# Rescheduling the attention tail (projection, norm, softmax denominators, token scatter) and software-pipelining the final layer norm of the expert phase

A Trainium2 kernel in raw Bass, reviewed for correctness before it was run.

## The reference

~~~python
import numpy as np
import jax
import jax.numpy as jnp
def _softmax(x, axis=-1):
    return jax.nn.softmax(x, axis=axis)
def _gelu(x):
    return jax.nn.gelu(x, approximate=True)
def _silu(x):
    return jax.nn.silu(x)
def _sigmoid(x):
    return jax.nn.sigmoid(x)
def _layernorm(x, axis=-1, eps=1e-05):
    m = jnp.mean(x, axis=axis, keepdims=True)
    v = jnp.var(x, axis=axis, keepdims=True)
    return (x - m) / jnp.sqrt(v + eps)
def _scatter_add(tgt, idx, src, axis=0):
    return tgt.at[idx].add(src)
def _segment_sum(src, seg, n):
    return jax.ops.segment_sum(src, seg, n)
kernel_name = 'mk_seq_postln_d1_jaxref_r4_5e6651'
def setup_inputs(seed: int=0):
    np.random.seed(seed)
    _w = jnp.asarray
    def _L0_attn_setup():
        import math
        import jax, jax.numpy as jnp
        import numpy as np
        B, S, DIM, HEADS = (1, 512, 256, 16)
        HEAD_DIM = DIM // HEADS
        key = jax.random.key(seed)
        ks = jax.random.split(key, 6)
        scale = DIM ** (-0.5)
        x = jax.random.normal(ks[0], (B, S, DIM), jnp.float32)
        wq = jax.random.normal(ks[1], (DIM, DIM), jnp.float32) * scale
        wk = jax.random.normal(ks[2], (DIM, DIM), jnp.float32) * scale
        wv = jax.random.normal(ks[3], (DIM, DIM), jnp.float32) * scale
        wo = jax.random.normal(ks[4], (DIM, DIM), jnp.float32) * scale
        pope_bias = -jax.random.uniform(ks[5], (HEADS, HEAD_DIM), jnp.float32) * 3.0
        return {'x': x, 'wq': wq, 'wk': wk, 'wv': wv, 'wo': wo, 'pope_bias': pope_bias}
    _L0_attn_in = _L0_attn_setup()
    def _L0_ffn_setup():
        import math
        import jax, jax.numpy as jnp
        import numpy as np
        D_MODEL = 256
        D_HIDDEN = 1024
        N_EXPERTS = 8
        TOP_K = 2
        CAPACITY_FACTOR = 1.25
        key = jax.random.key(seed)
        ks = jax.random.split(key, 8)
        s = 0.02
        x = jax.random.normal(ks[0], (4, 512, D_MODEL), dtype=jnp.float32)
        router_w = jax.random.normal(ks[1], (D_MODEL, N_EXPERTS), dtype=jnp.float32) * s
        router_b = jnp.zeros((N_EXPERTS,), dtype=jnp.float32)
        w1 = jax.random.normal(ks[2], (N_EXPERTS, D_MODEL, D_HIDDEN), dtype=jnp.float32) * s
        b1 = jnp.zeros((N_EXPERTS, D_HIDDEN), dtype=jnp.float32)
        w2 = jax.random.normal(ks[3], (N_EXPERTS, D_HIDDEN, D_MODEL), dtype=jnp.float32) * s
        b2 = jnp.zeros((N_EXPERTS, D_MODEL), dtype=jnp.float32)
        return {'x': x, 'router_w': router_w, 'router_b': router_b, 'w1': w1, 'b1': b1, 'w2': w2, 'b2': b2}
    _L0_ffn_in = _L0_ffn_setup()
    _d = {'L0_attn_x': _L0_attn_in['x'], 'L0_attn_wq': _L0_attn_in['wq'], 'L0_attn_wk': _L0_attn_in['wk'], 'L0_attn_wv': _L0_attn_in['wv'], 'L0_attn_wo': _L0_attn_in['wo'], 'L0_attn_pope_bias': _L0_attn_in['pope_bias'], 'L0_ffn_router_w': _L0_ffn_in['router_w'], 'L0_ffn_router_b': _L0_ffn_in['router_b'], 'L0_ffn_w1': _L0_ffn_in['w1'], 'L0_ffn_b1': _L0_ffn_in['b1'], 'L0_ffn_w2': _L0_ffn_in['w2'], 'L0_ffn_b2': _L0_ffn_in['b2']}
    _x0 = _d['L0_attn_x']
    _d['L0_attn_x'] = jax.random.normal(jax.random.fold_in(jax.random.key(seed), 1), (4, 1024, 256), dtype=_x0.dtype)
    del _x0
    return _d
def reference(L0_attn_x, L0_attn_wq, L0_attn_wk, L0_attn_wv, L0_attn_wo, L0_attn_pope_bias, L0_ffn_router_w, L0_ffn_router_b, L0_ffn_w1, L0_ffn_b1, L0_ffn_w2, L0_ffn_b2):
    def _L0_attn_ref(x, wq, wk, wv, wo, pope_bias):
        import math
        import jax, jax.numpy as jnp
        import numpy as np
        B, S, DIM, HEADS = (1, 512, 256, 16)
        HEAD_DIM = DIM // HEADS
        B_, S_, C = x.shape
        H = HEADS
        D = C // H
        q = jnp.einsum('bsc,oc->bso', x, wq).reshape(B_, S_, H, D).transpose(0, 2, 1, 3)
        k = jnp.einsum('bsc,oc->bso', x, wk).reshape(B_, S_, H, D).transpose(0, 2, 1, 3)
        v = jnp.einsum('bsc,oc->bso', x, wv).reshape(B_, S_, H, D).transpose(0, 2, 1, 3)
        inv_freqs = 10000.0 ** (-(jnp.arange(D, dtype=jnp.float32) / D))
        pos = jnp.arange(S_, dtype=jnp.float32)
        freqs = pos[:, None] * inv_freqs[None, :]
        bias = jnp.clip(pope_bias, -2.0 * math.pi, 0.0)
        freqs_with_bias = freqs[None, :, :] + bias[:, None, :]
        q_mag = jax.nn.softplus(q)
        k_mag = jax.nn.softplus(k)
        qp = freqs[None, None, :, :]
        kp = freqs_with_bias[None, :, :, :]
        q_embed = jnp.stack([q_mag * jnp.cos(qp), q_mag * jnp.sin(qp)], axis=-1).reshape(B_, H, S_, 2 * D)
        k_embed = jnp.stack([k_mag * jnp.cos(kp), k_mag * jnp.sin(kp)], axis=-1).reshape(B_, H, S_, 2 * D)
        scores = jnp.einsum('bhsd,bhtd->bhst', q_embed, k_embed) / D ** 0.5
        attn = jax.nn.softmax(scores, axis=-1)
        out = jnp.einsum('bhst,bhtd->bhsd', attn, v)
        out = out.transpose(0, 2, 1, 3).reshape(B_, S_, C)
        return jnp.einsum('bsc,oc->bso', out, wo)
    def _L0_ffn_ref(x, router_w, router_b, w1, b1, w2, b2):
        import math
        import jax, jax.numpy as jnp
        import numpy as np
        D_MODEL = 256
        D_HIDDEN = 1024
        N_EXPERTS = 8
        TOP_K = 2
        CAPACITY_FACTOR = 1.25
        B, T, D = x.shape
        N = B * T
        E = N_EXPERTS
        capacity = max(1, math.ceil(N / E * CAPACITY_FACTOR))
        x_flat = x.reshape(N, D)
        logits = x_flat.astype(jnp.float32) @ router_w + router_b
        gates = jax.nn.softmax(logits, axis=-1)
        _, topk_idx = jax.lax.top_k(gates, TOP_K)
        expert_mask = jax.nn.one_hot(topk_idx, E, dtype=jnp.int32).sum(1)
        pos = jnp.cumsum(expert_mask, axis=0) - 1
        expert_mask = expert_mask * (pos < capacity)
        valid = expert_mask > 0
        pos_c = jnp.where(valid, pos, capacity)
        e_idx = jnp.broadcast_to(jnp.arange(E), (N, E))
        dispatched = x_flat[:, None, :] * valid[:, :, None].astype(x.dtype)
        buf = jnp.zeros((E, capacity + 1, D), x.dtype).at[e_idx.ravel(), pos_c.ravel()].add(dispatched.reshape(N * E, D))
        buf = buf[:, :capacity]
        h = jax.nn.gelu(jnp.einsum('ecd,edh->ech', buf, w1) + b1[:, None, :], approximate=False)
        out = jnp.einsum('ech,ehd->ecd', h, w2) + b2[:, None, :]
        pos_g = jnp.minimum(pos_c, capacity - 1)
        gathered = out[e_idx, pos_g]
        weights = (gates * valid).astype(x.dtype)
        y = jnp.einsum('ned,ne->nd', gathered, weights)
        return y.reshape(B, T, D)
    x = L0_attn_x
    x = _layernorm(x + _L0_attn_ref(x, L0_attn_wq, L0_attn_wk, L0_attn_wv, L0_attn_wo, L0_attn_pope_bias), axis=-1)
    x = _layernorm(x + _L0_ffn_ref(x, L0_ffn_router_w, L0_ffn_router_b, L0_ffn_w1, L0_ffn_b1, L0_ffn_w2, L0_ffn_b2), axis=-1)
    return x
_drawn_inputs = setup_inputs
def setup_inputs(seed=0):
    import zlib
    import numpy as np
    out = dict(_drawn_inputs(seed))
    spreads = {'L0_ffn_router_b': (0.0, 0.473), 'L0_ffn_b1': (0.0, 0.8), 'L0_ffn_b2': (0.0, 0.4)}
    factors = {}
    for name, (base, spread) in spreads.items():
        noise = np.random.default_rng([zlib.crc32(name.encode()), seed]).standard_normal(out[name].shape)
        drawn = base * np.exp(spread * noise) if base else spread * noise
        out[name] = jnp.asarray(drawn.astype(out[name].dtype))
    for name, factor in factors.items():
        out[name] = (out[name] * factor).astype(out[name].dtype)
    return out
~~~

## The kernel before

This version passed the check below.

Parts that the change does not touch are left out, as marked.

~~~python
from contextlib import ExitStack
import concourse.bass as bass
from concourse import mybir
F32 = mybir.dt.float32
F32R = mybir.dt.float32r
BF16 = mybir.dt.bfloat16
I32 = mybir.dt.int32
ALU = mybir.AluOpType
ACT = mybir.ActivationFunctionType
AX = mybir.AxisListType
P = 128
BATCH, SEQ, DIM, HEADS = 4, 1024, 256, 16
HD = DIM // HEADS
EXPERTS, HIDDEN = 8, 1024
TOKENS = BATCH * SEQ
CAP = -(-TOKENS * 5 // (EXPERTS * 4))
SLOTS = EXPERTS * CAP
EPS = 1e-5
PI = 3.1415927410125732
KC = DIM // P
TB = SEQ // P
GH = 4
GROUPS = HEADS // GH
HALF = SEQ // 2
STEPS = 2 * TB
NG = BATCH * GROUPS
NSTEP = NG * STEPS
ROWS = 3 * 2 * HD
BOUND = 60.0
ST = CAP // P
HK = HIDDEN // P
CH = CAP // 2
GATES = DIM
TOKEN = DIM + EXPERTS
WIDE = TOKEN + 1
OOB = 2 * SLOTS
def misc_schedule():
# ... lines 38 to 45 left out
    for grp in range(0, NG - 2, 2):
        c, s0 = grp // 2 + 1, STEPS * grp
        for i in range(4):
            put(s0 + (2, 5, 10, 13)[i], ("qk", c, i))
            put(s0 + (5, 9, 14, 17)[i], ("norms", c, i))
        put(s0 + 18, ("count", c))
        if grp % GROUPS == 2:
            for i in range(4):
                put(s0 + STEPS + (4, 7, 12, 15)[i], ("v", grp // GROUPS + 1, i))
    for u, (b, t0, t1) in enumerate(UNITS):
        s0, t, tiles = STEPS * GROUPS * (b + 1), TAIL[u], range(t0 // 2, t1 // 2)
        for n, i in enumerate(tiles):
            put(s0 + t["project"][n], ("project", u, i))
        for n, i in enumerate(tiles):
            put(s0 + t["turn"][n], ("turn", u, i))
        for n, i in enumerate(tiles):
            put(s0 + t["router"][n], ("router", u, i))
        put(s0 + t["place"], ("place", u))
    return at
UNITS = [(b, 0, TB) for b in range(BATCH - 1)] + [(BATCH - 1, 0, TB // 2), (BATCH - 1, TB // 2, TB)]
TAIL = [dict(project=(8, 9, 11, 12), rstd=14, norm=15, turn=(19, 21, 23, 26), router=(20, 22, 25, 28),
             exp=29, top=30, place=31)] * (BATCH - 1) + [
    dict(project=(-1, 0), rstd=1, norm=1, turn=(2, 3), router=(3, 4), exp=5, top=6, place=8),
    dict(project=(5, 6), rstd=7, norm=7, turn=(9, 10), router=(10, 11), exp=12, top=12, place=13)]
def build(nc, x_d, xT_d, wq_d, wk_d, wv_d, wo_d, bias_d, wr_d, br_d, w1_d, b1_d, w2_d, b2_d,
          trig_d, ident_d, tri_d, blocks_d, rev_d, base_d, blank_d, number_d, tile_d, out):
    jobs = misc_schedule()
    first, last = min(jobs), NSTEP + TAIL[-1]["place"] + 1
    number, n = {}, 0
    for s in range(first, last + 1):
        for job in jobs.get(s, ()):
            number[job] = n
            n += 1
    split_d = nc.dram_tensor("split_scratch", (2, BATCH, 2, HEADS, 2 * HD, SEQ), F32).ap()
    disp_d = nc.dram_tensor("dispatched", (SLOTS, WIDE), F32).ap()
    sum_d = nc.dram_tensor("sum_scratch", (TOKENS + CAP, DIM), F32).ap()
    with ExitStack() as both:
        sb2 = lambda name, shape, dt=F32: both.enter_context(nc.sbuf_tensor(name, shape, dt))
        ident = sb2("ident", [P, P])
        area_k = sb2("area_k", [P, KC * 2 * SEQ])
        area_q = sb2("area_q", [P, GH, SEQ], F32R)
        area_s = sb2("area_s", [P, 2 * 2 * 2 * HALF], F32R)
        areas = (area_k, area_q, area_s)
        attention(nc, jobs, number, first, last, x_d, xT_d, wq_d, wk_d, wv_d, wo_d, bias_d, wr_d,
# ... lines 90 to 99 left out
def attention(nc, jobs, number, first, last, x_d, xT_d, wq_d, wk_d, wv_d, wo_d, bias_d, wr_d, br_d,
              trig_d, ident_d, tri_d, blocks_d, rev_d, base_d, blank_d, number_d, w1_d, w2_d,
              split_d, disp_d, sum_d, ident, areas):
    with ExitStack() as ctx:
        sb = lambda name, shape, dt=F32: ctx.enter_context(nc.sbuf_tensor(name, shape, dt))
        sem = lambda name: ctx.enter_context(nc.semaphore(name))
# ... lines 106 to 138 left out
        NPB, NSB = 4, 3
# ... lines 140 to 157 left out
        spsum = [ctx.enter_context(nc.psum_tensor(f"spsum{i}", [P, 2, HALF], F32)) for i in range(NSB)]
        opsum = ctx.enter_context(nc.psum_tensor("opsum", [P, HALF], F32))
        misc = ctx.enter_context(nc.psum_tensor("misc", [P, HALF], F32))
# ... lines 161 to 177 left out
        s_ofree, s_norm, s_aT = sem("s_ofree"), sem("s_onorm"), sem("s_aT")
        s_var, s_rstd, s_x1 = sem("s_var"), sem("s_rstd"), sem("s_x1")
        s_logit, s_gexp, s_mask, s_idx = sem("s_logit"), sem("s_gexp"), sem("s_mask"), sem("s_idx")
        s_scat, s_x1d = sem("s_scat"), sem("s_x1d")
        g_full, g_free, g_row = sem("s_gen_full"), sem("s_gen_free"), sem("s_gen_row")
        GEN = 2 * GH * TB
        NCONST = 9
        block = ctx.enter_context(nc.Block())
        early = sum(len(jobs.get(s, ())) for s in range(first, 0))
        late = sum(len(jobs.get(s, ())) for s in range(first, NSTEP + 1))
        banks = [misc, *(b[:, 0, :] for b in spsum)]
        def bank(job):
            n = number[job]
            if n < early:
                return banks[n % len(banks)]
            return banks[(n - late) % len(banks)] if n >= late else misc
        def jobs_at(s):
            return jobs.get(s, ())
        def sums_at(s):
            if s == NSTEP:
                return 2 * NG - 1
            return (s - 2) // TB - 1 if TB <= s - 2 < NSTEP and (s - 2) % TB == 0 else None
        def tail_at(s, what):
            for u, (b, _, _) in enumerate(UNITS):
                if s == STEPS * GROUPS * (b + 1) + TAIL[u][what]:
                    return u
            return None
        def stored(eng, c, i):
            if c:
                eng.wait_ge(s_store[i], 32 * c)
            else:
                eng.wait_ge(s_first[i], 32)
        def store(eng, c, i):
            b, ct, qk, half = c // KC, c % KC, i % 2, i // 2
            u = 4 * c + i
            eng.wait_ge(s_hi, u + 1)
            eng.wait_ge(s_split, u + 1)
            for part in range(2):
                eng.dma_start(split_d[qk, b, part, 8 * ct:8 * ct + 8, :, HALF * half:HALF * (half + 1)]
                              .rearrange("h (d t) n -> (h d) t n", t=2),
                              split[u % 2][:, part].bitcast(F32)
                              ).then_inc(s_store[i] if c else s_first[i], 16)
        @block.sync
        def _(sp):
            sp.dma_start(ang[:, 0, :], bias_d).then_inc(s_bias, 16)
            sp.dma_start(wqkv[:, 0], wq_d).then_inc(s_wqk, 16)
            sp.dma_start(xT, xT_d[0]).then_inc(s_xT, 16)
# ... lines 225 to 238 left out
            def fill(grp):
# ... lines 240 to 242 left out
                if grp >= 2:
                    sp.wait_ge(s_score, 2 * STEPS * (grp - 1))
                for qk, stack, terms in ((0, qst, (0, 0, 1)), (1, kst, (0, 1, 0))):
                    for r, part in enumerate(terms):
# ... lines 247 to 258 left out
                with sp.Else():
                    sp.sem_inc(g_row, 16)
            def gather_heads(blk):
                b, g, qh = blk // (2 * GROUPS), blk // 2 % GROUPS, blk % 2
                sp.wait_ge(s_norm, blk + 1)
                if b and blk % (2 * GROUPS) == 0:
                    sp.wait_ge(s_full, number["project", b - 1, 3] + 1)
                for j in range(GH):
                    r = (g % 2) * GH * HD + HD * j
                    sp.dma_start(aT[r:r + HD, g // 2, HALF * qh:HALF * (qh + 1)],
                                 onorm[32 * j:32 * j + HD, :]).then_inc(s_aT, 16)
            for i in range(4):
                store(sp, 0, i)
# ... lines 272 to 294 left out
        def _(pool):
# ... lines 296 to 306 left out
            def split_rest(c, i):
                u = 4 * c + i
                pool.wait_ge(s_raw, u + 1)
                if u:
                    pool.wait_ge(s_full, number["norms", (u - 1) // 4, (u - 1) % 4] + 1)
                pool.tensor_tensor(square[:], raw[:], raw[:], ALU.mult).then_inc(s_square, 1)
                pool.wait_ge(s_hi, u + 1)
                pool.tensor_tensor(split[u % 2][:, 1], emb[:], split[u % 2][:, 0].bitcast(F32),
                                   ALU.subtract).then_inc(s_split, 1)
                if c:
                    store(pool, c, i)
            def scatter(u):
                b, t0, t1 = UNITS[u]
                pool.wait_ge(s_x1, u + 1)
                pool.dma_start(sum_d[b * SEQ + P * t0:b * SEQ + P * t1].rearrange("(t p) d -> p t d", p=P),
                               res[:, t0:t1, 0:DIM]).then_inc(s_x1d, 16)
                pool.wait_ge(s_idx, u + 1)
                pool.wait_ge(s_zero, 32)
                for t in range(t0, t1):
                    for k in range(2):
                        pool.indirect_dma_start(
                            disp_d, bass.IndirectOffsetOnAxis(ap=scatter_idx[:, k, t:t + 1], axis=0),
                            res[:, t, :], None, bounds_check=SLOTS - 1,
                            oob_is_err=False).then_inc(s_scat, 16)
            def normalise(blk):
                pool.wait_ge(s_sums, blk + 1)
                if blk:
                    pool.wait_ge(s_aT, 16 * GH * blk)
                pool.tensor_tensor(onorm[:], oraw[:], oden[:], ALU.mult).then_inc(s_norm, 1)
            def weight_remainders():
                for n, (raw_w, parts_w) in enumerate(((raw1, w1s), (raw2, w2s))):
                    pool.wait_ge(s_whi, n + 1)
                    pool.tensor_tensor(parts_w[:, 1], raw_w, parts_w[:, 0].bitcast(F32), ALU.subtract)
            for s in range(first, last + 1):
                for job in jobs_at(s - 2):
                    if job[0] == "qk":
                        split_rest(*job[1:])
                if s == 4:
                    clear_slots()
                if s == NSTEP + 1:
                    weight_remainders()
                if (blk := sums_at(s)) is not None:
                    normalise(blk)
                for job in jobs_at(s):
                    if job[0] == "place":
                        scatter(job[1])
            pool.wait_ge(s_scat, 16 * 2 * TB * BATCH)
            pool.wait_ge(s_x1d, 16 * len(UNITS))
        @block.scalar
        def _(act):
            done = [0]
            def chained(ins):
                done[0] += 1
                ins.then_inc(s_actchain, 1)
                act.wait_ge(s_actchain, done[0])
            act.wait_ge(s_angle, 1)
            act.activation(ang[:, 3:5, :], ang[:, 1:3, :], ACT.Sin).then_inc(s_sin, 1)
            act.preload_act_table_set("natural_log_exp_and_others")
            def softplus(u):
                act.wait_ge(s_abs, u + 1)
                chained(act.activation(soft[:], soft[:], ACT.Exp))
                act.activation(soft[:], soft[:], ACT.Ln, bias=1.0).then_inc(s_soft, 1)
            def rstd_guess(u):
                _, t0, t1 = UNITS[u]
                act.wait_ge(s_var, u + 1)
                chained(act.activation(lnt[:, 1, t0:t1], lnt[:, 0, t0:t1], ACT.Ln))
                act.activation(lnt[:, 2, t0:t1], lnt[:, 1, t0:t1], ACT.Exp, scale=-0.5).then_inc(s_rstd, 1)
            def weight_halves():
                act.wait_ge(s_w0, 32)
                for i in range(4):
                    stored(act, NG // 2 - 1, i)
                act.copy(w1s[:, 0], raw1).then_inc(s_whi, 1)
                act.wait_ge(s_score, 2 * STEPS * (NG - 1))
                act.copy(w2s[:, 0], raw2).then_inc(s_whi, 1)
            def gates_exp(u):
                _, t0, t1 = UNITS[u]
                act.wait_ge(s_logit, u + 1)
                act.activation(rt[:, 1, t0:t1], rt[:, 1, t0:t1], ACT.Exp).then_inc(s_gexp, 1)
            for s in range(first, last + 1):
                if 0 <= s < NSTEP:
                    for u in (2 * s, 2 * s + 1):
# ... lines 388 to 390 left out
                        act.activation(prob[u % NPB][:], spsum[u % NSB][:].rearrange("p a n -> p (a n)"),
                                       ACT.Exp, scale=HD ** -0.5).then_inc(s_exp, 1)
                for job in jobs_at(s - 1):
                    if job[0] == "qk":
# ... lines 395 to 402 left out
        def _(pe):
# ... lines 404 to 411 left out
            def run(job):
# ... lines 413 to 438 left out
                elif kind == "project":
                    b, _, t1 = UNITS[c]
                    pe.wait_ge(s_aT, 16 * GH * (2 * GROUPS * (b + 1) - (t1 < TB)))
                    pe.wait_ge(s_const, 16 * NCONST)
                    for t in range(2):
# ... lines 444 to 447 left out
                elif kind == "turn":
                    pe.wait_ge(s_x1, c + 1)
                    for t in range(2):
                        for k in range(KC):
                            ins = pe.transpose(misc[:, P * (KC * t + k):P * (KC * t + k + 1)],
                                               res[:, 2 * i + t, P * k:P * (k + 1)], ident[:])
                elif kind == "router":
                    pe.wait_ge(s_free, number["turn", c, i] + 1)
                    for t in range(2):
                        for k in range(KC):
# ... lines 458 to 536 left out
        def _(dve):
# ... lines 538 to 542 left out
            counts = {}
            def tell(ins, s):
                counts[s.name] = counts.get(s.name, 0) + 1
                ins.then_inc(s, 1)
                dve.wait_ge(s, counts[s.name])
            link(dve.memset(ones_col[:], 1.0))
            link(dve.memset(opsum[:], 0.0))
            dve.wait_ge(s_bias, 16)
            link(dve.tensor_scalar(ang[:, 1, :], ang[:, 0, :], -2 * PI, 0.0, ALU.max, ALU.min))
            link(dve.tensor_scalar(ang[:, 1, :], ang[:, 1, :], PI, None, ALU.add))
# ... lines 553 to 590 left out
            def read_out(job):
# ... lines 592 to 631 left out
                elif kind == "router":
                    tell(dve.tensor_tensor(
                        rt[:, 0, 2 * i:2 * i + 2, :],
                        misc[:, 0:2 * EXPERTS].rearrange("p (t e) -> p t e", e=EXPERTS),
                        br[:].unsqueeze(1).to_broadcast((P, 2, EXPERTS)), ALU.add), s_free)
                    b, t0, t1 = UNITS[c]
                    if 2 * i + 2 == t1:
                        link(dve.tensor_reduce(rs[:, 0, t0:t1], rt[:, 0, t0:t1], AX.X, ALU.max))
                        tell(dve.tensor_tensor(rt[:, 1, t0:t1], rt[:, 0, t0:t1],
                                               wide(rs[:, 0, t0:t1], t1 - t0), ALU.subtract), s_logit)
                elif kind == "place":
                    _, t0, t1 = UNITS[c]
                    tell(dve.tensor_copy(rt[:, 6, t0:t1].rearrange("p t e -> p (t e)"),
                                         misc[:, 0:(t1 - t0) * EXPERTS]), s_free)
                    slots(c)
            def tell_flag():
                tell(dve.memset(top2[:, 0:1], 0.0), s_flag)
            def wide(a, n):
                return a.unsqueeze(2).to_broadcast((P, n, EXPERTS))
            def norm(u):
                _, t0, t1 = UNITS[u]
                dve.wait_ge(s_rstd, u + 1)
                newton(dve, link, lnt[:, :, t0:t1])
                for t in range(t0, t1):
                    ins = dve.tensor_scalar(res[:, t, 0:DIM], res[:, t, 0:DIM], mv[:, t, 0:1],
                                            lnt[:, 4, t:t + 1], ALU.subtract, ALU.mult)
                    if t < t1 - 1:
                        link(ins)
                tell(ins, s_x1)
            def top_two(u):
                b, t0, t1 = UNITS[u]
                T, n = slice(t0, t1), t1 - t0
                dve.wait_ge(s_gexp, u + 1)
                link(dve.tensor_reduce(rs[:, 1, T], rt[:, 1, T], AX.X, ALU.add))
                link(dve.reciprocal(rs[:, 2, T], rs[:, 1, T]))
                link(dve.tensor_tensor(rt[:, 2, T], rt[:, 1, T], wide(rs[:, 2, T], n), ALU.mult))
                link(dve.tensor_copy(res[:, T, GATES:GATES + EXPERTS], rt[:, 2, T]))
                link(dve.tensor_copy(res[:, T, TOKEN], token_no[:, TB * b + t0:TB * b + t1]))
                for k in range(2):
                    g, pick = rt[:, 2 + k, T], rt[:, 4 + k, T]
                    link(dve.tensor_reduce(rs[:, 3 + k, T], g, AX.X, ALU.max))
                    link(dve.tensor_tensor(rt[:, 7, T], g, wide(rs[:, 3 + k, T], n), ALU.is_equal))
                    link(dve.tensor_tensor(rt[:, 7, T], rt[:, 7, T], rev[:, T], ALU.mult))
                    link(dve.tensor_reduce(rs[:, 5, T], rt[:, 7, T], AX.X, ALU.max))
                    link(dve.tensor_tensor(pick, rt[:, 7, T], wide(rs[:, 5, T], n), ALU.is_equal))
# ... lines 677 to 682 left out
            def slots(u):
                b, t0, t1 = UNITS[u]
                T = slice(t0, t1)
# ... lines 686 to 691 left out
                for k in range(2):
                    link(dve.tensor_tensor(rt[:, 10, T], rt[:, 4 + k, T], rt[:, 8, T], ALU.mult))
                    link(dve.tensor_reduce(rs[:, 7, T], rt[:, 10, T], AX.X, ALU.add))
                    link(dve.tensor_tensor(rt[:, 11, T], rt[:, 10, T], rt[:, 9, T], ALU.mult))
                    link(dve.tensor_reduce(rs[:, 8, T], rt[:, 11, T], AX.X, ALU.add))
                    link(dve.tensor_scalar(rs[:, 9, T], rs[:, 7, T], -float(OOB), float(OOB),
                                           ALU.mult, ALU.add))
                    if k == 0 and t0 == 0 and b:
                        dve.wait_ge(s_scat, 16 * 2 * TB * b)
                    ins = dve.tensor_tensor(scatter_idx[:, k, T], rs[:, 8, T], rs[:, 9, T], ALU.add)
                    if k == 0:
                        link(ins)
                tell(ins, s_idx)
            def read_outputs(blk):
                dve.wait_ge(s_pv, TB * (blk + 1))
                if blk:
                    dve.wait_ge(s_norm, blk)
                tell(dve.tensor_copy(oraw[:], opsum[:]), s_ofree)
            def sums(blk):
                link(dve.stream_shuffle(oden[:], oraw[:], [HD] * 32))
                tell(dve.reciprocal(oden[:], oden[:]), s_sums)
            def general_maxima(grp):
                dve.wait_ge(s_flag, grp // 2 + 1)
                flag = dve.value_load(flags[0:1, grp // 2:grp // 2 + 1], min_val=0, max_val=P)
                with dve.If(flag > 0):
                    full, free = (GEN + 1) * grp, (GEN + 2) * grp
                    for m in range(GEN):
                        dve.wait_ge(g_full, full + m + 1)
                        dve.tensor_reduce(gmax[:, m:m + 1], misc[:], AX.X, ALU.max).then_inc(g_free, 1)
                    dve.wait_ge(g_free, free + GEN)
# ... lines 722 to 728 left out
            for s in range(first, last + 1):
                if 0 < s <= NSTEP and s % TB == 0:
                    read_outputs(s // TB - 1)
                if 0 <= s < NSTEP and s % STEPS == 0:
                    general_maxima(s // STEPS)
                for job in jobs_at(s):
                    read_out(job)
                for job in jobs_at(s - 2):
                    if job[0] == "qk":
                        split_unit(*job[1:])
                if s == first + 3:
                    set_up()
                    key_angles(0)
                if s == -1:
                    key_angles(1)
                if (u := tail_at(s, "norm")) is not None:
                    norm(u)
                if (u := tail_at(s, "top")) is not None:
                    top_two(u)
                if (blk := sums_at(s)) is not None:
                    sums(blk)
def newton(dve, link, lnt):
    link(dve.tensor_tensor(lnt[:, 3, :], lnt[:, 2, :], lnt[:, 2, :], ALU.mult))
    link(dve.tensor_tensor(lnt[:, 3, :], lnt[:, 3, :], lnt[:, 0, :], ALU.mult))
    link(dve.tensor_scalar(lnt[:, 3, :], lnt[:, 3, :], -0.5, 1.5, ALU.mult, ALU.add))
    link(dve.tensor_tensor(lnt[:, 4, :], lnt[:, 2, :], lnt[:, 3, :], ALU.mult))
def experts(nc, w1_d, b1_d, w2_d, b2_d, tile_d, disp_d, sum_d, ident, areas, out):
    TERMS = ((0, 0), (0, 1), (1, 0))
    with ExitStack() as ctx:
        sb = lambda name, shape, dt=F32: ctx.enter_context(nc.sbuf_tensor(name, shape, dt))
        sem = lambda name: ctx.enter_context(nc.semaphore(name))
        raw1, raw2, w1s_0, w2s_0 = weight_views(areas)
        w1s = [w1s_0, sb("w1s", [P, 2, KC, HIDDEN], F32R)[:]]
        w2s = [w2s_0, sb("w2s", [P, 2, HK, DIM], F32R)[:]]
        b1 = sb("b1", [P, EXPERTS, HK])
        b2 = sb("b2", [P, EXPERTS, DIM])
        tile_no = sb("tile_no", [P, ST])
# ... lines 766 to 769 left out
        NH = 3
        hraw = [sb(f"hraw{i}", [P, CAP]) for i in range(NH)]
        hid = sb("hid", [P, 2 * HK * CAP], F32R)
        hids = hid[:].rearrange("p (s k n) -> p s k n", s=2, k=HK)
        biased = [sb(f"biased{i}", [P, DIM]) for i in range(2)]
        eo = [sb(f"eo{i}", [P, ST, DIM]) for i in range(2)]
        area_k = areas[0]
        half = KC * SEQ
        y = [area_k[:, half * i:half * (i + 1)].rearrange("p (t d) -> p t d", t=TB) for i in range(2)]
        y += [sb(f"y{i}", [P, TB, DIM])[:] for i in range(2, BATCH)]
        stats = sb("stats2", [P, TB, 6])
        mv = sb("mv2", [P, BATCH, TB, 2])
        lnt = sb("lnt2", [P, 6, TB])
        scale = sb("scale2", [P, BATCH, TB])
        shift = sb("shift2", [P, BATCH, TB])
        hp = [ctx.enter_context(nc.psum_tensor(f"hp{i}", [P, 2, HALF], F32)) for i in range(2)]
        yp = [ctx.enter_context(nc.psum_tensor(f"yp{i}", [P, HALF], F32)) for i in range(2)]
        tp = [ctx.enter_context(nc.psum_tensor(f"tp{i}", [P, HALF], F32)) for i in range(2)]
        s_bias, s_w = sem("s_bias"), sem("s_w")
        s_whi, s_wlo = sem("s_whi2"), sem("s_wlo2")
        s_rows = [sem(f"s_rows{i}") for i in range(2)]
        s_turn, s_xhi, s_turned = sem("s_turn"), sem("s_xhi"), sem("s_turned")
        s_h, s_gelu, s_hhi, s_hid = sem("s_h"), sem("s_gelu"), sem("s_hhi"), sem("s_hid")
        s_y, s_biased, s_eo, s_add = sem("s_y"), sem("s_biased"), sem("s_eo"), sem("s_add")
        s_index = sem("s_index")
        s_load = [sem(f"s_load{b}") for b in range(BATCH)]
        s_var, s_rstd = sem("s_var2"), sem("s_rstd2")
        s_scale, s_done, s_donea, s_out = sem("s_scale"), sem("s_done"), sem("s_done_act"), sem("s_out")
        s_chain, s_actchain = sem("s_chain2"), sem("s_actchain2")
        block = ctx.enter_context(nc.Block())
        TURNS = ((0, 1), (2,), (3,), (4,), ())
        @block.sync
        def _(sp):
            def load_rows(e):
                if e >= 2:
                    sp.wait_ge(s_eo, ST * (e - 1))
                sp.dma_start(rows[e % 2][:], disp_d[e * CAP:(e + 1) * CAP].rearrange("(t p) d -> p t d", p=P)
                             ).then_inc(s_rows[e % 2], 16)
            def load_weights(e):
                if e >= 2:
                    sp.wait_ge(s_wlo, 2 * (e - 1))
                sp.dma_start(raw1, w1_d[e].rearrange("(k p) n -> p k n", p=P)).then_inc(s_w, 16)
                sp.dma_start(raw2, w2_d[e].rearrange("(k p) n -> p k n", p=P)).then_inc(s_w, 16)
            load_rows(0)
            sp.dma_start(b1[:], b1_d).then_inc(s_bias, 16)
            sp.dma_start(tile_no[:], tile_d).then_inc(s_bias, 16)
            load_weights(1)
            load_rows(1)
            sp.dma_start(b2[:].rearrange("p e d -> p (e d)"), b2_d.to_broadcast((P, EXPERTS * DIM))
                         ).then_inc(s_bias, 16)
            for e in range(2, EXPERTS):
                load_weights(e)
                load_rows(e)
            sp.wait_ge(s_add, 16 * ST * EXPERTS)
            for b in range(BATCH):
                sp.dma_start(y[b], sum_d[b * SEQ:(b + 1) * SEQ].rearrange("(t p) d -> p t d", p=P)
                             ).then_inc(s_load[b], 16)
            for b in range(BATCH):
                sp.wait_ge(s_done, b + 1)
                sp.wait_ge(s_donea, b + 1)
                sp.dma_start(out[b].rearrange("(t p) d -> p t d", p=P), y[b]).then_inc(s_out, 16)
            sp.wait_ge(s_out, 16 * BATCH)
        @block.gpsimd
        def _(pool):
# ... lines 834 to 838 left out
            for e in range(EXPERTS):
# ... lines 840 to 844 left out
                for t in range(ST):
                    pool.wait_ge(s_eo, ST * e + t + 1)
                    pool.indirect_dma_start(
                        sum_d, bass.IndirectOffsetOnAxis(ap=add_idx[e % 2][:, t:t + 1], axis=0),
                        eo[e % 2][:, t, :], None, bounds_check=TOKENS + CAP - 1,
                        compute_op=ALU.add).then_inc(s_add, 16)
        @block.tensor
        def _(pe):
            def turn(e, t):
                n = ST * e + t
                pe.wait_ge(s_rows[e % 2], 16 * (e // 2 + 1))
# ... lines 856 to 863 left out
            for e in range(EXPERTS):
# ... lines 865 to 879 left out
                for t in range(ST):
# ... lines 881 to 886 left out
                    for m in range(HK):
                        if t == 0:
                            pe.wait_ge(s_hid, HK * e + m + 1)
                        for i, (a, b) in enumerate(TERMS):
                            ins = pe.matmul(yp[n % 2][:, 0:DIM], hids[:, a, m, P * t:P * (t + 1)],
                                            w2s[e % 2][:, b, m, :], start=m == 0 and i == 0,
                                            stop=m == HK - 1 and i == 2)
                    ins.then_inc(s_y, 1)
        @block.scalar
        def _(act):
            def weight_half(e, n):
                raw_w, parts_w = ((raw1, w1s[e % 2]), (raw2, w2s[e % 2]))[n]
                act.wait_ge(s_w, 32 * e)
                if e >= 2:
                    act.wait_ge(s_y, ST * (e - 1))
                act.copy(parts_w[:, 0], raw_w).then_inc(s_whi, 1)
            act.wait_ge(s_bias, 48)
            for e in range(EXPERTS):
                for m in range(HK):
                    n = HK * e + m
                    act.wait_ge(s_h, n + 1)
                    if n >= NH:
                        act.wait_ge(s_hid, n - NH + 1)
                    act.activation(hraw[n % NH][:].rearrange("p (h n) -> p h n", h=2), hp[n % 2][:, :, 0:CH],
                                   ACT.Gelu, bias=b1[:, e, m:m + 1]).then_inc(s_gelu, 1)
                    if e + 1 < EXPERTS and m in (2, 4):
                        weight_half(e + 1, m // 2 - 1)
                for t in range(ST):
                    act.wait_ge(s_biased, ST * e + t + 1)
                    if t == 0 and e >= 2:
                        act.wait_ge(s_add, 16 * ST * (e - 1))
                    act.mul(eo[e % 2][:, t, :], biased[(ST * e + t) % 2][:],
                            rows[e % 2][:, t, GATES + e:GATES + e + 1]).then_inc(s_eo, 1)
            act.preload_act_table_set("natural_log_exp_and_others")
            def normalise(b):
                act.wait_ge(s_scale, b + 1)
                for t in range(TB // 2, TB):
                    ins = act.activation(y[b][:, t, :], y[b][:, t, :], ACT.Identity,
                                         bias=shift[:, b, t:t + 1], scale=scale[:, b, t:t + 1])
                ins.then_inc(s_donea, 1)
            for b in range(BATCH):
                act.wait_ge(s_var, b + 1)
                act.activation(lnt[:, 1, :], lnt[:, 0, :], ACT.Ln).then_inc(s_actchain, 1)
                act.wait_ge(s_actchain, b + 1)
                act.activation(lnt[:, 2, :], lnt[:, 1, :], ACT.Exp, scale=-0.5).then_inc(s_rstd, 1)
                normalise(b)
        @block.vector
        def _(dve):
            links = [0]
            def link(ins):
                links[0] += 1
                ins.then_inc(s_chain, 1)
                dve.wait_ge(s_chain, links[0])
            def turned(e, t):
                n = ST * e + t
                if t == 0 and e >= 2:
                    dve.wait_ge(s_h, HK * (e - 1))
                dve.wait_ge(s_turn, n + 1)
# ... lines 945 to 949 left out
            def index(e):
                dve.wait_ge(s_rows[e % 2], 16 * (e // 2 + 1))
                token = rows[e % 2][:, :, TOKEN]
                if e >= 2:
                    dve.wait_ge(s_add, 16 * ST * (e - 1))
                link(dve.scalar_tensor_tensor(extra[:], token, float(TOKENS), tile_no[:], ALU.is_ge, ALU.mult))
                dve.tensor_tensor(add_idx[e % 2][:], extra[:], token, ALU.add).then_inc(s_index, 1)
                dve.wait_ge(s_index, e + 1)
            for t in range(ST):
                turned(0, t)
            dve.wait_ge(s_bias, 48)
            for e in range(EXPERTS):
                for m in range(HK):
                    n = HK * e + m
                    dve.wait_ge(s_gelu, n + 1)
                    if m == 0 and e:
                        dve.wait_ge(s_y, ST * e)
                    dve.tensor_copy(hids[:, 0, m], hraw[n % NH][:]).then_inc(s_hhi, 1)
                    dve.wait_ge(s_hhi, n + 1)
                    dve.tensor_tensor(hids[:, 1, m], hraw[n % NH][:], hids[:, 0, m].bitcast(F32),
# ... lines 970 to 972 left out
                for t in range(ST):
                    if e + 1 < EXPERTS:
                        for tt in TURNS[t]:
                            turned(e + 1, tt)
                    n = ST * e + t
                    dve.wait_ge(s_y, n + 1)
                    if n >= 2:
                        dve.wait_ge(s_eo, n - 1)
                    dve.tensor_tensor(biased[n % 2][:], yp[n % 2][:, 0:DIM], b2[:, e, :], ALU.add
                                      ).then_inc(s_biased, 1)
            for b in range(BATCH):
                dve.wait_ge(s_load[b], 16)
                for t in range(TB):
                    link(dve.bn_stats(stats[:, t, :], y[b][:, t, :]))
                    link(dve.bn_aggr(mv[:, b, t, :], stats[:, t, :]))
                dve.tensor_scalar(lnt[:, 0, :], mv[:, b, :, 1], EPS, None, ALU.add).then_inc(s_var, 1)
                dve.wait_ge(s_var, b + 1)
                dve.wait_ge(s_rstd, b + 1)
                newton(dve, link, lnt)
                link(dve.tensor_copy(scale[:, b], lnt[:, 4, :]))
                dve.scalar_tensor_tensor(shift[:, b], mv[:, b, :, 0], -1.0, scale[:, b], ALU.mult, ALU.mult
                                         ).then_inc(s_scale, 1)
                dve.wait_ge(s_scale, b + 1)
                for t in range(TB // 2):
                    ins = dve.tensor_scalar(y[b][:, t, :], y[b][:, t, :], scale[:, b, t:t + 1],
                                            shift[:, b, t:t + 1], ALU.mult, ALU.add)
                    if t < TB // 2 - 1:
                        link(ins)
                ins.then_inc(s_done, 1)
                dve.wait_ge(s_done, b + 1)
def kernel(L0_attn_x, L0_attn_wq, L0_attn_wk, L0_attn_wv, L0_attn_wo, L0_attn_pope_bias,
           L0_ffn_router_w, L0_ffn_router_b, L0_ffn_w1, L0_ffn_b1, L0_ffn_w2, L0_ffn_b2):
    import numpy as np
    import concourse.bacc as bacc
    from concourse.bass_utils import run_bass_kernel_spmd
    def parts(a):
        a = np.asarray(a)
        return np.ascontiguousarray(a.reshape(-1, P, a.shape[1]).transpose(1, 0, 2))
    x = np.asarray(L0_attn_x)
    pos = np.arange(SEQ, dtype=np.float32)
    inv = (10000.0 ** -(np.arange(HD) / HD)).astype(np.float32)
    angle = (pos[None, :] * inv[:, None]).astype(np.float32).astype(np.float64)
    trig = np.stack([np.cos(angle), np.sin(angle)], axis=1).astype(np.float32)
    e = np.arange(EXPERTS, dtype=np.float32)
    arrays = {
        "x": np.ascontiguousarray(x.reshape(BATCH, TB, P, DIM).transpose(0, 2, 1, 3)),
        "xT": np.ascontiguousarray(x.reshape(BATCH, SEQ, KC, P).transpose(0, 3, 2, 1)),
        "wq": parts(np.asarray(L0_attn_wq).T),
        "wk": parts(np.asarray(L0_attn_wk).T),
# ... lines 1022 to 1030 left out
        "trig": np.ascontiguousarray(np.tile(trig, (P // HD, 1, 1))),
# ... lines 1032 to 1034 left out
        "rev": np.tile(EXPERTS - e, (P, TB)).astype(np.float32),
        "base": np.tile(e * CAP - 1, (P, TB)).astype(np.float32),
        "blank": np.pad(TOKENS + np.arange(P, dtype=np.float32)[:, None], ((0, 0), (TOKEN, 0))),
        "number": np.arange(TOKENS, dtype=np.float32).reshape(BATCH * TB, P).T.copy(),
        "tile": np.tile(P * np.arange(ST, dtype=np.float32), (P, 1)),
    }
    nc = bacc.Bacc("TRN2", target_bir_lowering=False, num_devices=1)
    args = [nc.dram_tensor(f"in_{n}", a.shape, mybir.dt.from_np(a.dtype), kind="ExternalInput").ap()
            for n, a in arrays.items()]
    out = nc.dram_tensor("out", (BATCH, SEQ, DIM), F32, kind="ExternalOutput").ap()
# ... lines 1045 to 1048 left out
~~~

## The change

The change spreads bursty work over more steps of the attention loop. The denominator reciprocal and the first layer norm are each cut in two halves run at different steps, and the token scatter issues one tile per step for the first three batches, with `TAIL` moved to match. In the expert phase, the final layer norm of batch b+1 starts its statistics before batch b is normalised, using one `lnt` per batch and two `stats` buffers. ScalarE takes six of the eight normalisation tiles, and `b1` gets its own semaphore so that GELU need not wait for `b2`.

~~~diff
--- before.py
+++ after.py
@@ -62,12 +62,13 @@
             put(s0 + t["router"][n], ("router", u, i))
         put(s0 + t["place"], ("place", u))
     return at
 UNITS = [(b, 0, TB) for b in range(BATCH - 1)] + [(BATCH - 1, 0, TB // 2), (BATCH - 1, TB // 2, TB)]
-TAIL = [dict(project=(8, 9, 11, 12), rstd=14, norm=15, turn=(19, 21, 23, 26), router=(20, 22, 25, 28),
-             exp=29, top=30, place=31)] * (BATCH - 1) + [
-    dict(project=(-1, 0), rstd=1, norm=1, turn=(2, 3), router=(3, 4), exp=5, top=6, place=8),
-    dict(project=(5, 6), rstd=7, norm=7, turn=(9, 10), router=(10, 11), exp=12, top=12, place=13)]
+TAIL = [dict(project=(11, 12, 14, 15), rstd=16, norm=17, norm2=19, turn=(20, 22, 24, 26),
+             router=(21, 23, 25, 27), exp=28, top=29, place=31)] * (BATCH - 1) + [
+    dict(project=(-1, 0), rstd=1, norm=1, norm2=1, turn=(2, 3), router=(3, 4), exp=5, top=5, place=8),
+    dict(project=(6, 7), rstd=8, norm=8, norm2=8, turn=(9, 10), router=(10, 11), exp=12, top=12,
+         place=13)]
 def build(nc, x_d, xT_d, wq_d, wk_d, wv_d, wo_d, bias_d, wr_d, br_d, w1_d, b1_d, w2_d, b2_d,
           trig_d, ident_d, tri_d, blocks_d, rev_d, base_d, blank_d, number_d, tile_d, out):
     jobs = misc_schedule()
     first, last = min(jobs), NSTEP + TAIL[-1]["place"] + 1
@@ -192,12 +193,13 @@
                 return banks[n % len(banks)]
             return banks[(n - late) % len(banks)] if n >= late else misc
         def jobs_at(s):
             return jobs.get(s, ())
-        def sums_at(s):
+        def sums_at(s, part):
             if s == NSTEP:
                 return 2 * NG - 1
-            return (s - 2) // TB - 1 if TB <= s - 2 < NSTEP and (s - 2) % TB == 0 else None
+            s -= (3, 6)[part]
+            return s // TB - 1 if TB <= s < NSTEP and s % TB == 0 else None
         def tail_at(s, what):
             for u, (b, _, _) in enumerate(UNITS):
                 if s == STEPS * GROUPS * (b + 1) + TAIL[u][what]:
                     return u
@@ -314,23 +316,24 @@
                 pool.tensor_tensor(split[u % 2][:, 1], emb[:], split[u % 2][:, 0].bitcast(F32),
                                    ALU.subtract).then_inc(s_split, 1)
                 if c:
                     store(pool, c, i)
-            def scatter(u):
+            def save(u):
                 b, t0, t1 = UNITS[u]
                 pool.wait_ge(s_x1, u + 1)
                 pool.dma_start(sum_d[b * SEQ + P * t0:b * SEQ + P * t1].rearrange("(t p) d -> p t d", p=P),
                                res[:, t0:t1, 0:DIM]).then_inc(s_x1d, 16)
                 pool.wait_ge(s_idx, u + 1)
                 pool.wait_ge(s_zero, 32)
-                for t in range(t0, t1):
+            def scatter(u, tiles):
+                for t in tiles:
                     for k in range(2):
                         pool.indirect_dma_start(
                             disp_d, bass.IndirectOffsetOnAxis(ap=scatter_idx[:, k, t:t + 1], axis=0),
                             res[:, t, :], None, bounds_check=SLOTS - 1,
                             oob_is_err=False).then_inc(s_scat, 16)
             def normalise(blk):
-                pool.wait_ge(s_sums, blk + 1)
+                pool.wait_ge(s_sums, 2 * blk + 2)
                 if blk:
                     pool.wait_ge(s_aT, 16 * GH * blk)
                 pool.tensor_tensor(onorm[:], oraw[:], oden[:], ALU.mult).then_inc(s_norm, 1)
             def weight_remainders():
@@ -344,13 +347,18 @@
                 if s == 4:
                     clear_slots()
                 if s == NSTEP + 1:
                     weight_remainders()
-                if (blk := sums_at(s)) is not None:
+                if (blk := sums_at(s, 1)) is not None:
                     normalise(blk)
-                for job in jobs_at(s):
-                    if job[0] == "place":
-                        scatter(job[1])
+                for u, (b, t0, t1) in enumerate(UNITS):
+                    t = s - (STEPS * GROUPS * (b + 1) + TAIL[u]["place"])
+                    if t == 0:
+                        save(u)
+                    if b < BATCH - 1 and t0 <= t < t1:
+                        scatter(u, (t,))
+                    elif b == BATCH - 1 and t == 0:
+                        scatter(u, range(t0, t1))
             pool.wait_ge(s_scat, 16 * 2 * TB * BATCH)
             pool.wait_ge(s_x1d, 16 * len(UNITS))
         @block.scalar
         def _(act):
@@ -647,18 +655,21 @@
             def tell_flag():
                 tell(dve.memset(top2[:, 0:1], 0.0), s_flag)
             def wide(a, n):
                 return a.unsqueeze(2).to_broadcast((P, n, EXPERTS))
-            def norm(u):
+            def norm(u, part):
                 _, t0, t1 = UNITS[u]
-                dve.wait_ge(s_rstd, u + 1)
-                newton(dve, link, lnt[:, :, t0:t1])
-                for t in range(t0, t1):
+                half = (t1 - t0) // 2
+                if part == 0:
+                    dve.wait_ge(s_rstd, u + 1)
+                    newton(dve, link, lnt[:, :, t0:t1])
+                for t in range(t0 + part * half, t0 + (part + 1) * half):
                     ins = dve.tensor_scalar(res[:, t, 0:DIM], res[:, t, 0:DIM], mv[:, t, 0:1],
                                             lnt[:, 4, t:t + 1], ALU.subtract, ALU.mult)
                     if t < t1 - 1:
                         link(ins)
-                tell(ins, s_x1)
+                if part == 1:
+                    tell(ins, s_x1)
             def top_two(u):
                 b, t0, t1 = UNITS[u]
                 T, n = slice(t0, t1), t1 - t0
                 dve.wait_ge(s_gexp, u + 1)
@@ -706,11 +717,13 @@
                 dve.wait_ge(s_pv, TB * (blk + 1))
                 if blk:
                     dve.wait_ge(s_norm, blk)
                 tell(dve.tensor_copy(oraw[:], opsum[:]), s_ofree)
-            def sums(blk):
-                link(dve.stream_shuffle(oden[:], oraw[:], [HD] * 32))
-                tell(dve.reciprocal(oden[:], oden[:]), s_sums)
+            def sums(part):
+                if part == 0:
+                    link(dve.stream_shuffle(oden[:], oraw[:], [HD] * 32))
+                half = oden[:, HALF // 2 * part:HALF // 2 * (part + 1)]
+                tell(dve.reciprocal(half, half), s_sums)
             def general_maxima(grp):
                 dve.wait_ge(s_flag, grp // 2 + 1)
                 flag = dve.value_load(flags[0:1, grp // 2:grp // 2 + 1], min_val=0, max_val=P)
                 with dve.If(flag > 0):
@@ -741,13 +754,16 @@
                     key_angles(0)
                 if s == -1:
                     key_angles(1)
                 if (u := tail_at(s, "norm")) is not None:
-                    norm(u)
+                    norm(u, 0)
+                if (u := tail_at(s, "norm2")) is not None:
+                    norm(u, 1)
                 if (u := tail_at(s, "top")) is not None:
                     top_two(u)
-                if (blk := sums_at(s)) is not None:
-                    sums(blk)
+                for part in range(2):
+                    if sums_at(s, part) is not None:
+                        sums(part)
 def newton(dve, link, lnt):
     link(dve.tensor_tensor(lnt[:, 3, :], lnt[:, 2, :], lnt[:, 2, :], ALU.mult))
     link(dve.tensor_tensor(lnt[:, 3, :], lnt[:, 3, :], lnt[:, 0, :], ALU.mult))
     link(dve.tensor_scalar(lnt[:, 3, :], lnt[:, 3, :], -0.5, 1.5, ALU.mult, ALU.add))
@@ -776,26 +792,25 @@
         area_k = areas[0]
         half = KC * SEQ
         y = [area_k[:, half * i:half * (i + 1)].rearrange("p (t d) -> p t d", t=TB) for i in range(2)]
         y += [sb(f"y{i}", [P, TB, DIM])[:] for i in range(2, BATCH)]
-        stats = sb("stats2", [P, TB, 6])
+        stats = [sb(f"stats2_{i}", [P, TB, 6]) for i in range(2)]
         mv = sb("mv2", [P, BATCH, TB, 2])
-        lnt = sb("lnt2", [P, 6, TB])
-        scale = sb("scale2", [P, BATCH, TB])
-        shift = sb("shift2", [P, BATCH, TB])
+        lnt = [sb(f"lnt2_{b}", [P, 6, TB]) for b in range(BATCH)]
+        DVE_TILES = 2
         hp = [ctx.enter_context(nc.psum_tensor(f"hp{i}", [P, 2, HALF], F32)) for i in range(2)]
         yp = [ctx.enter_context(nc.psum_tensor(f"yp{i}", [P, HALF], F32)) for i in range(2)]
         tp = [ctx.enter_context(nc.psum_tensor(f"tp{i}", [P, HALF], F32)) for i in range(2)]
-        s_bias, s_w = sem("s_bias"), sem("s_w")
+        s_b1, s_bias, s_w = sem("s_b1"), sem("s_bias2"), sem("s_w")
         s_whi, s_wlo = sem("s_whi2"), sem("s_wlo2")
         s_rows = [sem(f"s_rows{i}") for i in range(2)]
         s_turn, s_xhi, s_turned = sem("s_turn"), sem("s_xhi"), sem("s_turned")
         s_h, s_gelu, s_hhi, s_hid = sem("s_h"), sem("s_gelu"), sem("s_hhi"), sem("s_hid")
         s_y, s_biased, s_eo, s_add = sem("s_y"), sem("s_biased"), sem("s_eo"), sem("s_add")
         s_index = sem("s_index")
         s_load = [sem(f"s_load{b}") for b in range(BATCH)]
         s_var, s_rstd = sem("s_var2"), sem("s_rstd2")
-        s_scale, s_done, s_donea, s_out = sem("s_scale"), sem("s_done"), sem("s_done_act"), sem("s_out")
+        s_shift, s_done, s_donea, s_out = sem("s_shift"), sem("s_done"), sem("s_done_act"), sem("s_out")
         s_chain, s_actchain = sem("s_chain2"), sem("s_actchain2")
         block = ctx.enter_context(nc.Block())
         TURNS = ((0, 1), (2,), (3,), (4,), ())
         @block.sync
@@ -810,9 +825,9 @@
                     sp.wait_ge(s_wlo, 2 * (e - 1))
                 sp.dma_start(raw1, w1_d[e].rearrange("(k p) n -> p k n", p=P)).then_inc(s_w, 16)
                 sp.dma_start(raw2, w2_d[e].rearrange("(k p) n -> p k n", p=P)).then_inc(s_w, 16)
             load_rows(0)
-            sp.dma_start(b1[:], b1_d).then_inc(s_bias, 16)
+            sp.dma_start(b1[:], b1_d).then_inc(s_b1, 16)
             sp.dma_start(tile_no[:], tile_d).then_inc(s_bias, 16)
             load_weights(1)
             load_rows(1)
             sp.dma_start(b2[:].rearrange("p e d -> p (e d)"), b2_d.to_broadcast((P, EXPERTS * DIM))
@@ -899,9 +914,9 @@
                 act.wait_ge(s_w, 32 * e)
                 if e >= 2:
                     act.wait_ge(s_y, ST * (e - 1))
                 act.copy(parts_w[:, 0], raw_w).then_inc(s_whi, 1)
-            act.wait_ge(s_bias, 48)
+            act.wait_ge(s_b1, 16)
             for e in range(EXPERTS):
                 for m in range(HK):
                     n = HK * e + m
                     act.wait_ge(s_h, n + 1)
@@ -917,20 +932,24 @@
                         act.wait_ge(s_add, 16 * ST * (e - 1))
                     act.mul(eo[e % 2][:, t, :], biased[(ST * e + t) % 2][:],
                             rows[e % 2][:, t, GATES + e:GATES + e + 1]).then_inc(s_eo, 1)
             act.preload_act_table_set("natural_log_exp_and_others")
+            def rstd_guess(b):
+                act.wait_ge(s_var, b + 1)
+                act.activation(lnt[b][:, 1, :], lnt[b][:, 0, :], ACT.Ln).then_inc(s_actchain, 1)
+                act.wait_ge(s_actchain, b + 1)
+                act.activation(lnt[b][:, 2, :], lnt[b][:, 1, :], ACT.Exp, scale=-0.5).then_inc(s_rstd, 1)
             def normalise(b):
-                act.wait_ge(s_scale, b + 1)
-                for t in range(TB // 2, TB):
+                act.wait_ge(s_shift, b + 1)
+                for t in range(DVE_TILES, TB):
                     ins = act.activation(y[b][:, t, :], y[b][:, t, :], ACT.Identity,
-                                         bias=shift[:, b, t:t + 1], scale=scale[:, b, t:t + 1])
+                                         bias=lnt[b][:, 5, t:t + 1], scale=lnt[b][:, 4, t:t + 1])
                 ins.then_inc(s_donea, 1)
-            for b in range(BATCH):
-                act.wait_ge(s_var, b + 1)
-                act.activation(lnt[:, 1, :], lnt[:, 0, :], ACT.Ln).then_inc(s_actchain, 1)
-                act.wait_ge(s_actchain, b + 1)
-                act.activation(lnt[:, 2, :], lnt[:, 1, :], ACT.Exp, scale=-0.5).then_inc(s_rstd, 1)
-                normalise(b)
+            for b in range(BATCH + 1):
+                if b < BATCH:
+                    rstd_guess(b)
+                if b:
+                    normalise(b - 1)
         @block.vector
         def _(dve):
             links = [0]
             def link(ins):
@@ -956,9 +975,9 @@
                 dve.tensor_tensor(add_idx[e % 2][:], extra[:], token, ALU.add).then_inc(s_index, 1)
                 dve.wait_ge(s_index, e + 1)
             for t in range(ST):
                 turned(0, t)
-            dve.wait_ge(s_bias, 48)
+            dve.wait_ge(s_bias, 32)
             for e in range(EXPERTS):
                 for m in range(HK):
                     n = HK * e + m
                     dve.wait_ge(s_gelu, n + 1)
@@ -979,28 +998,33 @@
                     if n >= 2:
                         dve.wait_ge(s_eo, n - 1)
                     dve.tensor_tensor(biased[n % 2][:], yp[n % 2][:, 0:DIM], b2[:, e, :], ALU.add
                                       ).then_inc(s_biased, 1)
-            for b in range(BATCH):
+            def variances(b):
                 dve.wait_ge(s_load[b], 16)
                 for t in range(TB):
-                    link(dve.bn_stats(stats[:, t, :], y[b][:, t, :]))
-                    link(dve.bn_aggr(mv[:, b, t, :], stats[:, t, :]))
-                dve.tensor_scalar(lnt[:, 0, :], mv[:, b, :, 1], EPS, None, ALU.add).then_inc(s_var, 1)
+                    ins = dve.bn_stats(stats[b % 2][:, t, :], y[b][:, t, :])
+                link(ins)
+                for t in range(TB):
+                    ins = dve.bn_aggr(mv[:, b, t, :], stats[b % 2][:, t, :])
+                link(ins)
+                dve.tensor_scalar(lnt[b][:, 0, :], mv[:, b, :, 1], EPS, None, ALU.add).then_inc(s_var, 1)
                 dve.wait_ge(s_var, b + 1)
+            def normalise(b):
                 dve.wait_ge(s_rstd, b + 1)
-                newton(dve, link, lnt)
-                link(dve.tensor_copy(scale[:, b], lnt[:, 4, :]))
-                dve.scalar_tensor_tensor(shift[:, b], mv[:, b, :, 0], -1.0, scale[:, b], ALU.mult, ALU.mult
-                                         ).then_inc(s_scale, 1)
-                dve.wait_ge(s_scale, b + 1)
-                for t in range(TB // 2):
-                    ins = dve.tensor_scalar(y[b][:, t, :], y[b][:, t, :], scale[:, b, t:t + 1],
-                                            shift[:, b, t:t + 1], ALU.mult, ALU.add)
-                    if t < TB // 2 - 1:
-                        link(ins)
+                newton(dve, link, lnt[b])
+                dve.scalar_tensor_tensor(lnt[b][:, 5, :], mv[:, b, :, 0], -1.0, lnt[b][:, 4, :],
+                                         ALU.mult, ALU.mult).then_inc(s_shift, 1)
+                dve.wait_ge(s_shift, b + 1)
+                for t in range(DVE_TILES):
+                    ins = dve.tensor_scalar(y[b][:, t, :], y[b][:, t, :], lnt[b][:, 4, t:t + 1],
+                                            lnt[b][:, 5, t:t + 1], ALU.mult, ALU.add)
                 ins.then_inc(s_done, 1)
-                dve.wait_ge(s_done, b + 1)
+            for b in range(BATCH + 1):
+                if b < BATCH:
+                    variances(b)
+                if b:
+                    normalise(b - 1)
 def kernel(L0_attn_x, L0_attn_wq, L0_attn_wk, L0_attn_wv, L0_attn_wo, L0_attn_pope_bias,
            L0_ffn_router_w, L0_ffn_router_b, L0_ffn_w1, L0_ffn_b1, L0_ffn_w2, L0_ffn_b2):
     import numpy as np
     import concourse.bacc as bacc
~~~

## The check

The check is the build for the chip, then a run in the instruction-level simulator with its race detector on. The run must end, and the outputs must be finite and agree with the reference within bounds. The ways it can end:

A. it passes
B. a data race: two accesses to the same memory (SBUF, PSUM or DRAM) that nothing orders, a PSUM bank conflict among them
C. a semaphore race: a wait that different increments can meet, or an increment or clear that is not ordered with a wait and can change what the wait sees
D. deadlock or hang: instructions wait on each other for ever, whether the build finds the cycle, the simulator stops, or the run times out
E. NaN or inf turns up in an output or on the way
F. wrong values: finite, but they differ from the reference by more than the check allows
G. a read of memory that was never written or still holds another tile's data, or an access out of bounds
H. the build refuses the kernel: no space, an operand or instruction that the hardware rules do not allow, or a check of the builder such as low-precision accumulation
I. the chip stops the program with an error

## The review, before the run

**Denominators.** Part 0 of block blk runs at step 8(blk+1)+3 and part 1 at 8(blk+1)+6. Block 30 lands on 251 and 254, and both parts return 31 at step 256. Steps 259 and 262 are excluded by `s < NSTEP`.
- VectorE increments `s_sums` twice per block, and Pool waits `2 * blk + 2`.
- The shuffle overwrites `oden` only after `read_outputs(blk)` has waited `s_norm >= blk`, so Pool's previous read is finished.
- The second reciprocal reads shuffled data that `link` has completed.

**`aT` and `onorm`.** The last block of batch b-1 is normalised at 64b+6. Its projection now starts at 64b+11 and waits for all 512·b increments of `s_aT`.
- `gather_heads(8b)` follows `normalise(8b)` at 64b+14 and waits for projection 3 at 64b+15.
- The next normalise, at 64b+22, needs that gather, so there is no cycle there.
- Unit 3 projects at 255 and needs block 30, normalised at 254. Block 31 writes the other half of `aT`.

**Tail order, b < 3.** Project 15, rstd 16, norm 17, norm2 19, turn 20, router 27, exp 28, top 29, place 31. Between these stages each wait points to an earlier step, or to a ScalarE step that does not need the waiting VectorE step.

**Tail order, last two units.** exp and top share step 261, and rstd, norm and norm2 share 264. ScalarE needs only VectorE's router output at 260 and its variance at 263. Job order stays the same, so late bank rotation does too.

**Split norm.** Halves are 4+4 tiles, or 2+2 for the last units. `newton` runs once. Every part 0 tile is linked, and only part 1 raises `s_x1`, so PE's turn and Pool's save see the whole unit.

**Scatter.** `t` runs 0..7 at steps place..place+7. `save` runs first and waits for `s_idx`. The last units issue `range(0, 4)` and `range(4, 8)`. The total is 16·2·8·4 = 1024, which matches the final wait. `slots` still waits for the previous batch's full count before rewriting `scatter_idx`.

**Least trusted place.** The sync queue's loop is not shown. A reload of `res` there that waits for `s_scat` now waits for step 64b+38 instead of 64b+31. Pool runs `normalise(8b+3)` at 64b+38 before the last tile's scatter, and that needs gather 8b+2. A reload queued ahead of that gather would deadlock. Ordinary time order puts gather 8b+2 (normalised at 64b+30) first. A `fill(4b+1)` queued behind gather 8b would be the similar risk.

**Expert norm pipeline.** VectorE runs var0, var1, norm0, var2, norm1, and so on. ScalarE runs rstd0, rstd1, norm0, rstd2, and so on. ScalarE's wait for var(b+1) precedes norm(b) on both engines, so there is no cycle.
- `lnt` and `mv` are per batch.
- `stats[b % 2]` is reused only after linked `bn_aggr` reads.
- Eight `bn_stats` share one link on the last. The Trainium skill's VectorE page says same-engine read-after-write needs a semaphore. Here one sits on the last instruction of a FIFO queue. The passing kernel already relied on this form when ScalarE raised only the last tile's `s_donea`.
- `s_shift` follows the linked row 4, so ScalarE sees both scale and shift. Tiles 0–1 and 2–7 are disjoint. Output waits for `s_done` and `s_donea`.

**Semaphores and space.** `s_b1` gets 16 and ScalarE waits 16. `s_bias2` gets 16+16 and VectorE waits 32. VectorE alone uses `tile_no` and `b2` in the code shown. SBUF grows by 512 bytes per partition, on an estimated 195 KiB of about 208 KiB.

**Numerics.** The formulas are unchanged. Row 5 is `-mean * rstd`, as `shift` was. `lnt` has six rows, so index 5 is valid.

Chances: A 76, B 6, C 3, D 8, E 1, F 2, G 1, H 2, I 1.

Forecast: A

## The result

The version passed the check.

## Why

The version passed. That settles ordering, termination and values for that run in the simulator. The lines below explain why.

**Half-width reciprocals.** Part 0 of block blk runs at step 8(blk+1)+3 and part 1 at 8(blk+1)+6. Both parts of block 31 run at step 256, because `if s == NSTEP` ignores `part`. Steps 259 and 262 are excluded by `s < NSTEP`.
- Each part raises `s_sums` once, and Pool waits for `2 * blk + 2`, so it multiplies only after both halves are done.
- The shuffle is inside `if part == 0`. If it ran again in part 1, columns 0–255 would hold raw denominators when Pool multiplies. The result would be finite but wrong (not run).
- `oraw` is rewritten only after `dve.wait_ge(s_norm, blk)`.

**Split norm.** Only part 1 executes `tell(ins, s_x1)`. If both parts raised it, `pe.wait_ge(s_x1, c + 1)` for unit 0 would open after tiles 0–3, and the waits of later units would open early too (not run). Part 1 reads `mv` and `lnt` rows that the shown code does not rewrite between steps 17 and 19.

**Spread scatter.** For the first three batches the step offset `t` is also the tile number, which works because `t0` is 0. Each tile is issued once. The last two units issue `range(t0, t1)` at once. The total is 16·2·8·4 = 1024, the value of the final wait. `scatter_idx` is rewritten only after `dve.wait_ge(s_scat, 16 * 2 * TB * b)`. Before batch 3 that is 768, the full count of the three earlier batches. Unit 3's own scatters wait for `s_idx`, so they cannot help meet it.

**Partial projection.** Unit 3 waits for `s_aT` at 64·31 = 1984. Block 31's copies cannot fill that count early, because `normalise(31)` itself waits for 1984 before it raises `s_norm`.

**Job numbers.** `number` is recomputed from the new schedule, so waits such as `number["project", b - 1, 3] + 1` move with it. A literal count would have gone stale.

**Final layer norm.** The code now works on two batches at a time, and the buffers follow: `lnt` is per batch and `stats` alternates by `b % 2`. A single shared `lnt` would let `variances(1)` write row 0 before `normalise(0)` had run `newton` on it. With rows 4 and 5 kept per batch, the `scale` copy is no longer needed. `newton` ends in a linked write of row 4, and `s_shift` is raised by the later write of row 5, so ScalarE finds both. VectorE takes tiles 0–1 and ScalarE 2–7. The output copy waits for `s_done` and `s_donea`.

**Bias semaphore.** `s_b1` has one copy and a wait of 16. `s_bias2` has two copies and a wait of 32. With three copies on one semaphore, ScalarE waiting for 16 could have been satisfied by increments of another copy (not run).

**Not settled.** The pass does not show whether the new schedule is faster. The sync loop's body, `put` and the other left-out lines took part in the run, so its end shows no deadlock there. Their exact order cannot be argued from the text above.

## On a chip

The final norm now waits only on the last of eight `bn_stats` and the last of eight `bn_aggr` before reading all eight results. The skill page on VectorE says the pipeline drain does not make a same-engine read-after-write safe and measured stale reads between two consecutive instructions with no semaphore, and the PSUM skill page calls the VectorE queue strict FIFO, but nothing shown measures this exact form on a chip. Whether the spread-out schedule runs faster there also rests on nothing shown.

## The review in hindsight

The forecast was right. It rested on counting both parts of every block against `2 * blk + 2`, on the scatter total of 1024, and on the buffer check for the pipelined norm, where `lnt` and `mv` are per batch and `stats[b % 2]` is reused only after linked reads.

The largest doubt, a reload on the sync queue standing ahead of a gather, was traced to real steps. `normalise(8b+3)` is at 64b+38, the same step as the last tile's scatter. The review then left the doubt open, because that loop is not printed. That is fair, and the run ended.

There is one real gap. "Job order stays the same" holds for the last two units, and so for the late bank rotation. In the first three batches the projections moved from offsets 8, 9, 11, 12 to 11, 12, 14, 15, past some `qk` and `norms` jobs at the offsets printed in `misc_schedule`. The order on the `misc` bank therefore does change there. The review did not say so, nor that `number` is recomputed from the schedule and carries the waits along.

The SBUF figure of about 195 KiB depends partly on left-out allocations. Only the growth of 512 bytes can be counted from the diff.

## What to carry to other kernels

When one step is cut into parts, count how often its semaphore now rises, and check that every waiter either expects the new count or is signalled by the last part only. When a loop is pipelined so that the next trip starts before the current one ends, check that every buffer live across the overlap has its own copy or a wait before reuse. When several DMA copies that can be in flight together share a semaphore, a wait below their full total does not say which copy landed, so a consumer that needs one copy early should have a semaphore of its own.
